# A change to a kernel

A Trainium2 kernel in raw Bass for eight cores. Each change is traced through the code before it is run; then its result is given, and at the end why.

## The inputs

From the reference program:

~~~python
kernel_name = 'mk_sandwich_d1_jaxref_2048_863d0d'
def setup_inputs(seed: int = 0):
    np.random.seed(seed)
    _w = jnp.asarray
    def _L0_attn_setup():
        import jax, jax.numpy as jnp
        import numpy as np
        BATCH, SEQ, D_MODEL, N_HEADS, D_HEAD = (2, 2048, 2048, 16, 128)
        ATTN_SCALE = np.sqrt(D_HEAD).astype(np.float32)
        IGNORE = jnp.float32(-100000.0)
        key = jax.random.key(seed)
        ks = jax.random.split(key, 5)
        init = 1.0 / np.sqrt(D_MODEL)
        return {'x': jax.random.normal(ks[0], (BATCH, SEQ, D_MODEL), jnp.float32), 'W_Q': jax.random.normal(ks[1], (N_HEADS, D_MODEL, D_HEAD), jnp.float32) * init, 'W_K': jax.random.normal(ks[2], (N_HEADS, D_MODEL, D_HEAD), jnp.float32) * init, 'W_V': jax.random.normal(ks[3], (N_HEADS, D_MODEL, D_HEAD), jnp.float32) * init, 'W_O': jax.random.normal(ks[4], (N_HEADS, D_HEAD, D_MODEL), jnp.float32) * init, 'b_Q': jnp.zeros((N_HEADS, D_HEAD), jnp.float32), 'b_K': jnp.zeros((N_HEADS, D_HEAD), jnp.float32), 'b_V': jnp.zeros((N_HEADS, D_HEAD), jnp.float32), 'b_O': jnp.zeros((D_MODEL,), jnp.float32)}
    _L0_attn_in = _L0_attn_setup()
    def _L0_ffn_setup():
        import jax, jax.numpy as jnp
        import numpy as np
        def binarize_weight(w):
            alpha = jnp.mean(jnp.abs(w), axis=tuple(range(1, w.ndim)), keepdims=True)
            bw = jnp.where(w >= 0, 1.0, -1.0) * alpha
            return jax.lax.stop_gradient(bw - w) + w
        key = jax.random.key(seed)
        k1, k2, k3 = jax.random.split(key, 3)
        in_features, out_features = (2048, 2048)
        x = jax.random.normal(k1, (8, 2048, in_features), dtype=jnp.float32)
        std = np.sqrt(2.0 / out_features).astype(np.float32)
        weight = jax.random.normal(k2, (out_features, in_features), dtype=jnp.float32) * std
        bias = jax.random.normal(k3, (out_features,), dtype=jnp.float32) * 0.01
        return {'x': x, 'weight': weight, 'bias': bias}
    _L0_ffn_in = _L0_ffn_setup()
    _d = {
        "L0_attn_x": _L0_attn_in["x"],
        "L0_attn_W_Q": _L0_attn_in["W_Q"],
        "L0_attn_W_K": _L0_attn_in["W_K"],
        "L0_attn_W_V": _L0_attn_in["W_V"],
        "L0_attn_W_O": _L0_attn_in["W_O"],
        "L0_attn_b_Q": _L0_attn_in["b_Q"],
        "L0_attn_b_K": _L0_attn_in["b_K"],
        "L0_attn_b_V": _L0_attn_in["b_V"],
        "L0_attn_b_O": _L0_attn_in["b_O"],
        "L0_ffn_weight": _L0_ffn_in["weight"],
        "L0_ffn_bias": _L0_ffn_in["bias"],
    }
    _x0 = _d["L0_attn_x"]
    _d["L0_attn_x"] = jax.random.normal(jax.random.fold_in(jax.random.key(seed), 1), (8, 2048, 2048), dtype=_x0.dtype)
    del _x0
    return _d
~~~

## The kernel

This version passes the check below. Parts that the changes do not touch are left out, as marked.

~~~python
import math
import numpy as np
import ml_dtypes
import concourse.bass as bass
import concourse.mybir as mybir
from concourse.bass_utils import run_bass_kernel_spmd
F32 = mybir.dt.float32
BF16 = mybir.dt.bfloat16
F8 = mybir.dt.float8e4
AF = mybir.ActivationFunctionType
ALU = mybir.AluOpType
AX = mybir.AxisListType
BF = ml_dtypes.bfloat16
SEQ = 2048
DM = 2048
H = 16
NCH = 16
NT = 16
NG = 4
NPAIR = H // 2
STEPS = 40
NPT = 12
VW = 130
C_ATTN = 1.0 / math.sqrt(128.0)
GBASE = (0, 4, 12, 24)
SIGN_AT = (5, 9, 13, 17, 25, 29, 33, 37)
def place(n):
    h, k = divmod(n, STEPS)
    g = 3 if k >= 24 else 2 if k >= 12 else 1 if k >= 4 else 0
    return h, g, k - GBASE[g]
def fill_groups(h):
    if h == H - 1:
        return [("VB", i) for i in range(4, 16)] + [("P", i) for i in range(4)]
    kn = [("K", i) for i in range(2 if h == 0 else 0, 4)]
    kn += [("Q", 0), ("Q", 1), ("NK", 0), ("Q", 2), ("Q", 3)]
    first = 8 * (h % 2)
    if h == H - 2:
        kn += [("VB", 0), ("VB", 1), ("NQ", 0), ("VB", 2), ("VB", 3)]
    elif h // 2 + 1 < NPAIR:
        v = "VA" if h >= H - 4 else "V"
        kn += [(v, first + i) for i in range(2)] + [("NQ", 0)] + [(v, first + i) for i in range(2, 8)]
    if h == 11:
        kn += [("AL", i) for i in range(4)]
    return kn
COST = {"K": (16, 1.0), "Q": (16, 1.0), "V": (16, 0.5), "VA": (16, 0.26), "VB": (16, 0.26), "NK": (1, 1.5),
        "NQ": (1, 1.5), "AL": (1, 4.0), "P": (16, 1.0)}
def fill_pace(h):
    groups = fill_groups(h)
    split = len(groups)
    if h == H - 1:
        split = 12
# ... lines 52 to 68 left out
SEQ_C = [("P", 1)]
# ... lines 70 to 72 left out
def build_program():
    nc = bass.Bass("TRN2", target_bir_lowering=False)
    x_h = nc.dram_tensor("x", [SEQ, DM], F32, kind="ExternalInput")
    wq_h = nc.dram_tensor("wq", [H, 128, NCH * 128], F32, kind="ExternalInput")
    wk_h = nc.dram_tensor("wk", [H, 128, NCH * 128], F32, kind="ExternalInput")
    wv_h = nc.dram_tensor("wv", [NPAIR, 128, NCH * 256], F32, kind="ExternalInput")
    wo_h = nc.dram_tensor("wo", [H, 128, DM], F32, kind="ExternalInput")
    bqk_h = nc.dram_tensor("bqk", [128, 2 * H], F32, kind="ExternalInput")
    bv_h = nc.dram_tensor("bv", [NPAIR, 256], F32, kind="ExternalInput")
    bo_h = nc.dram_tensor("bo", [DM], F32, kind="ExternalInput")
    fwt_h = nc.dram_tensor("fwt", [DM, DM], F32, kind="ExternalInput")
    fb_h = nc.dram_tensor("fb", [DM], F32, kind="ExternalInput")
    eye_h = nc.dram_tensor("eye", [128, 128], BF16, kind="ExternalInput")
    tri_h = nc.dram_tensor("tri", [128, 128], BF16, kind="ExternalInput")
    onem_h = nc.dram_tensor("onem", [128, 128], BF16, kind="ExternalInput")
    mean_h = nc.dram_tensor("meanw", [128, 128], F32, kind="ExternalInput")
    small_h = nc.dram_tensor("small", [128, 3], F32, kind="ExternalInput")
    out_h = nc.dram_tensor("out", [SEQ, DM], F32, kind="ExternalOutput")
    zs_h = nc.dram_tensor("zs", [SEQ, DM], BF16)
    sg_h = nc.dram_tensor("sg", [NCH, 128, DM], F8)
    R1 = nc.alloc_sbuf_tensor("r1", [128, NCH * SEQ], BF16)
    lnT = R1.rearrange("p (c s) -> p c s", c=NCH)
    R2 = nc.alloc_sbuf_tensor("r2", [128, H * DM], BF16)
    r2f = R2.bitcast(F32)
    xa = [r2f[:, i * DM:(i + 1) * DM] for i in range(4)]
    ln1bf = [R2[:, b:b + DM] for b in (16384, 18432, 28672, 30720)]
    wk0, wq0, wv0 = R2[:, 20480:22528], R2[:, 22528:24576], R2[:, 24576:28672]
    fwst = [r2f[:, i * DM:(i + 1) * DM] for i in range(2)]
    sgn = [R2.bitcast(F8)[:, 16384 + i * DM:16384 + (i + 1) * DM] for i in range(2)]
    bw = R1.bitcast(F8)[:, 0:NCH * DM].rearrange("p (c n) -> p c n", c=NCH)
    r1f = R1.bitcast(F32)
    aacc = r2f[:, 6144:8192]
    WS = nc.alloc_sbuf_tensor("ws", [128, 37504], BF16)
# ... lines 106 to 111 left out
    P = [WS[:, 24704 + i * 512:24704 + (i + 1) * 512] for i in range(NPT)]
# ... lines 113 to 117 left out
    xin = [wsf[:, 0:2048], wsf[:, 2048:4096], r1f[:, 12288:14336], r1f[:, 14336:16384]]
    zT = [WS[:, 8192:10240], WS[:, 10240:12288]]
    s1 = wsf[:, 8192:10240]
    s2 = [wsf[:, 10272:12320], wsf[:, 12352:14400]]
    ln3T = [R1[:, 16384 + i * DM:16384 + (i + 1) * DM] for i in range(2)]
    ln3 = [R1[:, 20480 + i * DM:20480 + (i + 1) * DM] for i in range(2)]
    fbbc, bobc = WS[:, 30848:32896], WS[:, 34944:36992]
    albc = nc.alloc_sbuf_tensor("albc", [128, DM], BF16)
    eye = nc.alloc_sbuf_tensor("eye_sb", [128, 128], BF16)
    tri = nc.alloc_sbuf_tensor("tri_sb", [128, 128], BF16)
    onem = nc.alloc_sbuf_tensor("onem_sb", [128, 128], BF16)
    meanw = nc.alloc_sbuf_tensor("mean_sb", [128, 128], F32)
    bqk = nc.alloc_sbuf_tensor("bqk_sb", [128, 2 * H], F32)
    small = nc.alloc_sbuf_tensor("small_sb", [128, 3], F32)
    eps, tiny, lnc = (small[:, i:i + 1] for i in range(3))
    st6 = [nc.alloc_sbuf_tensor(f"st6_{i}", [128, 24], F32) for i in range(3)]
    mv2 = [nc.alloc_sbuf_tensor(f"mv2_{i}", [128, 2], F32) for i in range(3)]
    rstd = [nc.alloc_sbuf_tensor(f"rstd_{i}", [128, 1], F32) for i in range(3)]
    warm = nc.alloc_sbuf_tensor("warm", [128, 2], F32)
    corr = nc.alloc_sbuf_tensor("corr", [128, 6], F32)
    red = nc.alloc_sbuf_tensor("red", [128, 2], F32)
    gat = nc.alloc_sbuf_tensor("gat", [128, 8], F32)
    mxb = nc.alloc_sbuf_tensor("mxb", [128, 2], F32)
    lgb = nc.alloc_sbuf_tensor("lgb", [128, 4], F32)
    mneg = [nc.alloc_sbuf_tensor(f"mneg_{i}", [128, 1], F32) for i in range(2)]
    rz = [nc.alloc_sbuf_tensor(f"rz_{i}", [128, 2], F32) for i in range(2)]
    sc = [nc.alloc_psum_tensor(f"sc{i}", [128, 512], F32) for i in range(3)]
    zb = [nc.alloc_psum_tensor(f"zb{i}", [128, 512], F32) for i in range(3)]
    fb = [nc.alloc_psum_tensor(f"fb{i}", [128, 512], F32) for i in range(2)]
# ... lines 147 to 149 left out
    ringA = [sc[0], sc[1], fb[0], fb[1]]
    sem = nc.alloc_semaphore
    s_const, s_eye, s_x = sem("const"), sem("eye"), [sem(f"x{i}") for i in range(4)]
    s_x0, s_small, s_warm = sem("x0_left"), sem("small"), sem("warm")
    a_apc = sem("a_apc")
    s_wst, a_cast = [sem(f"wst{i}") for i in range(4)], sem("a_cast")
    s_wk, s_wq, s_wv, s_bv = sem("wk"), sem("wq"), sem("wv"), [sem("bv0"), sem("bv1")]
    s_one = sem("ones")
    s_zw = [sem("zw0"), sem("zw1"), sem("zw2")]
    s_fw, s_sw = [sem("fw0"), sem("fw1")], [sem("sw0"), sem("sw1")]
    s_wo, s_bw = sem("wo"), [sem(f"bw{i}") for i in range(4)]
    s_bo, s_fbb = sem("bo"), sem("fbb")
    s_zt, s_lt = [sem("zt0"), sem("zt1")], [sem("lt0"), sem("lt1")]
    s_xc, s_out = [sem(f"xc{i}") for i in range(4)], [sem("out0"), sem("out1")]
    a_aggr, a_rstd, a_app, a_tr, a_ev = (sem(n) for n in ("a_aggr", "a_rstd", "a_app", "a_tr", "a_ev"))
    k_mm, q_mm, v_mm, nk_mm, nq_mm, al_mm = (sem(n) for n in ("k_mm", "q_mm", "v_mm", "nk_mm", "nq_mm", "al_mm"))
    k_ev, q_ev, v_ev, nk_rd, nq_rd, al_ev = (sem(n) for n in ("k_ev", "q_ev", "v_ev", "nk_rd", "nq_rd", "al_ev"))
    k_sq, q_sq, m_mx, m_neg = sem("k_sq"), sem("q_sq"), sem("m_mx"), sem("m_neg")
    t_sc, t_exp, t_msk, t_av, t_zev = (sem(n) for n in ("t_sc", "t_exp", "t_msk", "t_av", "t_zev"))
    f_abs, f_sgn = sem("f_abs"), sem("f_sgn")
    p_mm, p_ev, p_aggr, p_r2, p_x2, p_ag3, p_r3, p_ln3 = (
        sem(n) for n in ("p_mm", "p_ev", "p_aggr", "p_r2", "p_x2", "p_ag3", "p_r3", "p_ln3"))
    o_mm, o_ev, o_ag4, o_r4, o_cor, o_x3 = (
        sem(n) for n in ("o_mm", "o_ev", "o_ag4", "o_r4", "o_cor", "o_x3"))
    o_cor2, o_fb, o_add = sem("o_cor2"), sem("o_fb"), sem("o_add")
    def freed(h, kind, i):
        return {"K": (k_ev, 4 * (h + 1) + i + 1), "Q": (q_ev, 4 * (h + 1) + i + 1),
                "NK": (nk_rd, h + 2), "NQ": (nq_rd, h + 2),
                "V": (v_ev, 16 * (h // 2 + 1) + i + 1), "AL": (al_ev, i + 1),
                "VA": (v_ev, 16 * (NPAIR - 1) + i + 1), "VB": (v_ev, 16 * NPAIR + i + 1), "P": (p_ev, i + 1),
                "FK": (k_ev, 4 + i + 1)}[kind]
    def msk_done(n):
        h, g, j = place(n)
        return 16 * h + j + 1
# ... lines 184 to 193 left out
    bank_of, before = {}, {}
# ... lines 195 to 201 left out
    bank_c, before_c = {}, {}
    ring_c = [sc[1], sc[2], zb[2], sc[0], zb[0], zb[1], bank_of[(H - 1, "P", 2)], bank_of[(H - 1, "P", 3)]]
    first_c = [(t_exp, H * STEPS - 2), (t_exp, H * STEPS - 1), (t_zev, 8 * H - 2), (t_exp, H * STEPS),
               (t_zev, 8 * H - 1), (t_zev, 8 * H), (p_ev, 3), (p_ev, 4)]
    groups_c = [(kind, i, s) for kind, i in SEQ_C for s in range(4)]
    for m, (kind, i, s) in enumerate(groups_c):
        bank_c[(kind, i, s)] = ring_c[m % 8]
        if m < 8:
            before_c[(kind, i, s)] = first_c[m]
        else:
            pk, pi, ps = groups_c[m - 8]
            before_c[(kind, i, s)] = (p_ev if pk == "P" else o_ev, 4 * pi + ps + 1)
    for s in range(4):
        bank_c[("P", 0, s)] = bank_of[(H - 1, "P", s)]
    def tensor(e):
        def transposes_a(t):
            for half in range(2):
                e.wait_ge((a_app, a_apc)[half], t + 1)
                if t > 1:
                    e.wait_ge(a_ev, 2 * (t - 2) + half + 1)
                for c in range(8):
                    cc = half * 8 + c
                    ins = e.transpose(ta[2 * (t % 2) + half][:, c * 128:(c + 1) * 128],
                                      ln1bf[t % 4][:, cc * 128:(cc + 1) * 128], eye[:])
                ins.then_inc(a_tr, 1)
        def group(kind, i, bank, wk, wq, wv, sq):
            if kind == "K" or kind == "Q" or kind == "FK":
                w = wq if kind == "Q" else wk
                for c in range(NCH):
                    ins = e.matmul(bank[:], w[:, c * 128:(c + 1) * 128], lnT[:, c, i * 512:(i + 1) * 512],
                                   start=(c == 0), stop=(c == NCH - 1))
                    if c == NCH - 1:
                        ins.then_inc(q_mm if kind == "Q" else k_mm, 1)
                    yield
            elif kind == "V":
                for c in range(NCH):
                    ins = e.matmul(bank[:, 0:256], lnT[:, c, i * 128:(i + 1) * 128], wv[:, c * 256:(c + 1) * 256],
                                   start=(c == 0), stop=(c == NCH - 1))
                    if c == NCH - 1:
                        ins.then_inc(v_mm, 1)
                    yield
            elif kind == "VA" or kind == "VB":
                half = 0 if kind == "VA" else 128
                for c in range(NCH):
                    ins = e.matmul(bank[:, 0:128], lnT[:, c, i * 128:(i + 1) * 128],
                                   wv[:, c * 256 + half:c * 256 + half + 128], start=(c == 0), stop=(c == NCH - 1))
                    if c == NCH - 1:
                        ins.then_inc(v_mm, 1)
                    yield
            elif kind == "P":
                for c in range(NCH):
                    ins = e.matmul(bank[:], zT[0][:, c * 128:(c + 1) * 128],
                                   R2[:, c * DM + i * 512:c * DM + (i + 1) * 512], start=(c == 0), stop=(c == NCH - 1))
                    if c == NCH - 1:
                        ins.then_inc(p_mm, 1)
                    yield
            elif kind == "AL":
                e.matmul(bank[:], meanw[:], aacc[:, i * 512:(i + 1) * 512], start=True, stop=True).then_inc(al_mm, 1)
                yield
            else:
                for j in range(4):
                    ins = e.matmul(bank[32 * j:32 * j + 32, :], onem[:, 0:32], sq[:, j * 512:(j + 1) * 512],
                                   start=True, stop=True)
                ins.then_inc(nk_mm if kind == "NK" else nq_mm, 1)
                yield
        def filler():
            for h in range(H):
                for kind, i in fill_groups(h):
# ... lines 270 to 285 left out
                    if kind == "AL":
                        e.wait_ge(f_abs, 4 * NCH)
                    yield from group(kind, i, bank_of[(h, kind, i)], wk1, wq1, wv1, sqb)
        def score(n):
            h, g, j = place(n)
            if n >= 3:
                e.wait_ge(t_exp, n - 2)
            if g == 0 and j == 0:
                e.wait_ge(k_ev, 4 * h + 4)
                e.wait_ge(q_ev, 4 * h + 4)
                if h == 0:
                    e.wait_ge(nq_rd, 1)
            c0 = max(0, j - 4 * g) * 128
            e.matmul(sc[n % 3][:, c0:512], kT[h % 2][:, j * 128:(j + 1) * 128],
                     qT[h % 2][:, g * 512 + c0:(g + 1) * 512], start=True, stop=True).then_inc(t_sc, 1)
        def weigh(n):
            h, g, j = place(n)
# ... lines 303 to 313 left out
            for r in range(r0, 4):
# ... lines 315 to 317 left out
                ins = e.matmul(zb[u % 3][:, (r % 2) * VW:(r % 2) * VW + 129], P[n % NPT][:, r * 128:(r + 1) * 128],
                               V2[(h // 2) % 2][:, j, h % 2, 0:129],
                               start=(j == 0 and r % 2 == 0), stop=(j == 4 * g + r), skip_group_check=True)
            ins.then_inc(t_av, 1)
        e.wait_ge(s_eye, 16)
        for kind, i in order_a:
# ... lines 324 to 365 left out
        def proj(i, s):
            if s == 0:
                e.wait_ge(s_zt[i % 2], 16 * (i // 2 + 1))
            sem_b, v = before_c[("P", i, s)]
            e.wait_ge(sem_b, v)
            for hh in range(H):
                ins = e.matmul(bank_c[("P", i, s)][:], zT[i % 2][:, hh * 128:(hh + 1) * 128],
                               R2[:, hh * DM + s * 512:hh * DM + (s + 1) * 512], start=(hh == 0), stop=(hh == H - 1))
            ins.then_inc(p_mm, 1)
        def ffn(i, s):
            if s == 0:
                e.wait_ge(s_lt[i % 2], 16 * (i // 2 + 1))
            sem_b, v = before_c[("F", i, s)]
            e.wait_ge(sem_b, v)
            for c in range(NCH):
                if i == 0 and s == 0 and c % 4 == 0:
                    e.wait_ge(s_bw[c // 4], 64)
                ins = e.matmul(bank_c[("F", i, s)][:], ln3T[i % 2][:, c * 128:(c + 1) * 128],
                               bw[:, c, s * 512:(s + 1) * 512], start=(c == 0), stop=(c == NCH - 1))
            ins.then_inc(o_mm, 1)
        for kind, i in SEQ_C:
            for s in range(4):
                if kind == "P":
                    proj(i, s)
                else:
                    ffn(i, s)
    def vector(e):
        def stats(src, par):
            for g in range(4):
                e.bn_stats(st6[par][:, 6 * g:6 * g + 6], src[:, 512 * g:512 * (g + 1)])
            e.drain()
            return e.bn_aggr(mv2[par][:], st6[par][:])
        def v_evac(pair, t, bank):
            e.wait_ge(v_mm, 16 * pair + t + 1)
            if t == 0:
                e.wait_ge(s_bv[pair % 2], 16 * (pair // 2 + 1))
                if pair >= 2:
                    e.wait_ge(t_av, (2 * pair - 2) * STEPS)
            e.tensor_tensor(V2[pair % 2][:, t, :, 0:128], bank[:, 0:256].rearrange("p (h e) -> p h e", h=2),
                            bvbc[pair % 2].rearrange("p (h e) -> p h e", h=2), ALU.add).then_inc(v_ev, 1)
        def v_evac_half(t, hh, bank):
            e.wait_ge(v_mm, 16 * (NPAIR - 1 + hh) + t + 1)
            if t == 0 and hh == 0:
                e.wait_ge(s_bv[1], 16 * (NPAIR // 2))
                e.wait_ge(t_av, (H - 4) * STEPS)
            e.tensor_tensor(V2[1][:, t, hh, 0:128], bank[:, 0:128], bvbc[1][:, hh * 128:(hh + 1) * 128],
                            ALU.add).then_inc(v_ev, 1)
        def square(h, which):
            if which == 0:
                e.wait_ge(k_ev, 4 * h + 4)
                if h > 0:
                    e.wait_ge(nq_mm, h)
                e.tensor_mul(sqb, kT[h % 2], kT[h % 2]).then_inc(k_sq, 1)
            else:
                e.wait_ge(q_ev, 4 * h + 4)
                if h > 0:
                    e.wait_ge(nk_mm, h + 1)
                e.tensor_mul(sqb if h > 0 else sqa, qT[h % 2], qT[h % 2]).then_inc(q_sq, 1)
        def norm_max(h, which, bank):
            e.wait_ge(nk_mm if which == 0 else nq_mm, h + 1)
            e.reduce_max(red[:, which:which + 1], bank[:], AX.X).then_inc(nk_rd if which == 0 else nq_rd, 1)
            if which == 1:
                e.wait_ge(nq_rd, h + 1)
# ... lines 429 to 435 left out
                for j in range(1, 4):
                    ins = e.tensor_copy(mxb[32 * j:32 * j + 32, :], mxb[0:32, :])
                ins.then_inc(m_mx, 1)
        def z_evac(h, g, half):
            gi = 4 * h + g
            u = 2 * gi + half
            e.wait_ge(t_av, h * STEPS + GBASE[g] + 4 * g + 2 * half + 2)
            e.reciprocal(rz[half][:].rearrange("p (b e) -> p b e", b=2), zv[u % 3][:, :, 128:129])
            if half == 0 and gi >= 3:
                e.wait_ge(s_zw[gi % 3], 16 * (gi // 3))
            e.drain()
            e.tensor_tensor(zst[gi % 3][:, half * 256:(half + 1) * 256].rearrange("p (b e) -> p b e", b=2),
                            zv[u % 3][:, :, 0:128],
                            rz[half][:].rearrange("p (b e) -> p b e", b=2).to_broadcast([128, 2, 128]),
                            ALU.mult).then_inc(t_zev, 1)
        def sign_abs(c, q):
            cols = slice(q * 512, (q + 1) * 512)
            w = fwst[c % 2][:, cols]
            n = 4 * c + q
            if q == 0:
                e.wait_ge(s_fw[c % 2], 16 * (c // 2 + 1))
                if c >= 2:
                    e.wait_ge(s_sw[c % 2], 16 * (c // 2))
            e.tensor_scalar(sgn[c % 2][:, cols], w, 0.0, 0.5, ALU.is_ge, ALU.subtract, saturate=False).then_inc(f_sgn, 1)
            if c == 0:
                e.scalar_tensor_tensor(aacc[:, cols], w, -1.0, w, ALU.mult, ALU.max).then_inc(f_abs, 1)
            else:
                e.wait_ge(f_sgn, n + 1)
                e.scalar_tensor_tensor(w, w, -1.0, w, ALU.mult, ALU.max)
                e.wait_ge(f_abs, n - 3)
                e.drain()
                e.tensor_tensor(aacc[:, cols], aacc[:, cols], w, ALU.add).then_inc(f_abs, 1)
        def alpha(i, bank):
            e.wait_ge(al_mm, i + 1)
            with nc.allow_low_precision(reason="binarized weight is a bf16 matmul operand"):
                e.tensor_copy(albc[:, i * 512:(i + 1) * 512], bank[:]).then_inc(al_ev, 1)
        def front_evac(i, s):
            e.wait_ge(p_mm, 4 * i + s + 1)
            if s == 0:
                if i == 0:
                    e.wait_ge(s_bo, 16)
                    e.wait_ge(t_av, (H - 2) * STEPS)
                else:
                    e.wait_ge(p_x2, i)
                    e.wait_ge(p_r2, i)
            e.tensor_tensor(s1[:, s * 512:(s + 1) * 512], bank_c[("P", i, s)][:], bobc[:, s * 512:(s + 1) * 512],
                            ALU.add).then_inc(p_ev, 1)
            e.wait_ge(p_ev, 4 * i + s + 1)
            e.bn_stats(st6[0][:, 6 * s:6 * s + 6], s1[:, s * 512:(s + 1) * 512])
            if s == 3:
                e.drain()
                e.bn_aggr(mv2[0][:], st6[0][:]).then_inc(p_aggr, 1)
        e.memset(warm[:, 0:1], 1.0).then_inc(s_warm, 1)
        for i in range(2):
            e.memset(V2[i][:, :, :, 128:129], 1.0).then_inc(s_one, 1)
        def stats_a(t):
# ... lines 492 to 494 left out
            if t == 0:
# ... lines 496 to 501 left out
                e.drain()
                e.bn_aggr(mv2[0][:], st6[0][:]).then_inc(a_aggr, 1)
            else:
                e.wait_ge(s_x[t % 4], 16 * (t // 4 + 1))
                stats(xa[t % 4], t % 3).then_inc(a_aggr, 1)
        def apply_a(t):
            e.drain()
            e.wait_ge(a_rstd, t + 1)
            if t >= 4:
                e.wait_ge(a_tr, 2 * (t - 4) + 1)
            e.tensor_scalar(ln1bf[t % 4][:, 0:1024], xa[t % 4][:, 0:1024], mv2[t % 3][:, 0:1], rstd[t % 3][:, 0:1],
                            ALU.subtract, ALU.mult).then_inc(a_app, 1)
        stats_a(0)
        apply_a(0)
# ... lines 516 to 562 left out
        def front_x2(i):
            xi = xin[i % 4]
            e.wait_ge(p_r2, i + 1)
            e.drain()
            if i >= 4:
                e.wait_ge(o_cor2, i - 3)
            e.tensor_tensor(corr[:, i % 4:i % 4 + 1], mv2[0][:, 0:1], rstd[0][:, 0:1], ALU.mult)
            e.wait_ge(s_xc[i % 4], 16 * (i // 4 + 1))
            e.scalar_tensor_tensor(xi, s1, rstd[0][:, 0:1], xi, ALU.mult, ALU.add).then_inc(p_x2, 1)
            e.wait_ge(p_x2, i + 1)
            if i > 0:
                e.wait_ge(p_r3, i)
                e.wait_ge(p_ln3, i)
            stats(xi, 1).then_inc(p_ag3, 1)
            e.wait_ge(p_ag3, i + 1)
            e.wait_ge(p_r3, i + 1)
            e.scalar_tensor_tensor(corr[:, 5:6], mv2[1][:, 0:1], -1.0, rstd[1][:, 0:1], ALU.mult, ALU.mult).then_inc(o_cor, 1)
        def back_evac(i, s):
            b = i % 2
            e.wait_ge(o_mm, 4 * i + s + 1)
            if s == 0:
                if i == 0:
                    e.wait_ge(s_fbb, 16)
                if i >= 2:
                    e.wait_ge(s_out[b], 16 * (i // 2))
                if i > 0:
                    e.wait_ge(o_r4, i)
            cols = slice(s * 512, (s + 1) * 512)
            e.tensor_tensor(s2[b][:, cols], bank_c[("F", i, s)][:], albc[:, cols], ALU.mult).then_inc(o_ev, 1)
            e.wait_ge(o_ev, 4 * i + s + 1)
            e.tensor_tensor(s2[b][:, cols], s2[b][:, cols], fbbc[:, cols], ALU.add).then_inc(o_fb, 1)
            e.wait_ge(o_fb, 4 * i + s + 1)
            e.bn_stats(st6[2][:, 6 * s:6 * s + 6], s2[b][:, cols])
            if s == 3:
                e.drain()
                e.bn_aggr(mv2[2][:], st6[2][:]).then_inc(o_ag4, 1)
        def back_corr(i):
            e.wait_ge(o_r4, i + 1)
            if i > 0:
                e.wait_ge(o_x3, 4 * i)
            if i == NT - 1:
                for s in range(4):
                    cols = slice(s * 512, (s + 1) * 512)
                    e.scalar_tensor_tensor(s2[i % 2][:, cols], s2[i % 2][:, cols], rstd[2][:, 0:1], xin[i % 4][:, cols],
                                           ALU.mult, ALU.add).then_inc(o_add, 1)
                    if s == 0:
                        shift_corr(i)
            else:
                shift_corr(i)
                e.scalar_tensor_tensor(s2[i % 2], s2[i % 2], rstd[2][:, 0:1], xin[i % 4],
                                       ALU.mult, ALU.add).then_inc(o_add, 4)
        def shift_corr(i):
            e.drain()
            e.scalar_tensor_tensor(corr[:, 4:5], mv2[2][:, 0:1], rstd[2][:, 0:1], corr[:, i % 4:i % 4 + 1],
                                   ALU.mult, ALU.add)
            e.drain()
            e.tensor_scalar(corr[:, 4:5], corr[:, 4:5], -1.0, None, ALU.mult).then_inc(o_cor2, 1)
        front_x2(0)
        for kind, i in SEQ_C:
            for s in range(4):
                if kind == "P":
                    front_evac(i, s)
                else:
                    back_evac(i, s)
            if kind == "P":
                front_x2(i)
            else:
                back_corr(i)
    def scalar(e):
        def rstd_of(par):
            e.activation(rstd[par][:], mv2[par][:, 1:2], AF.Ln, bias=eps, scale=1.0)
            e.drain()
            return e.activation(rstd[par][:], rstd[par][:], AF.Exp, bias=0.0, scale=-0.5)
        def kq_evac(h, kind, i, bank):
            if kind == "K":
                e.wait_ge(k_mm, 4 * h + i + 1)
                e.activation(kT[h % 2][:, i * 512:(i + 1) * 512], bank[:], AF.Identity,
                             bias=bqk[:, H + h:H + h + 1], scale=1.0).then_inc(k_ev, 1)
            else:
                e.wait_ge(q_mm, 4 * h + i + 1)
                e.activation(qT[h % 2][:, i * 512:(i + 1) * 512], bank[:], AF.Identity,
                             bias=bqk[:, h:h + 1], scale=1.0).then_inc(q_ev, 1)
        def bound(h):
            e.wait_ge(m_mx, h + 1)
            e.activation(lgb[:, 0:2], mxb[:], AF.Ln, bias=tiny, scale=1.0)
            e.drain()
            e.activation(lgb[:, 2:3], lgb[:, 0:1], AF.Identity, bias=lnc, scale=0.5)
            e.drain()
            e.activation(lgb[:, 3:4], lgb[:, 1:2], AF.Exp, bias=lgb[:, 2:3], scale=0.5)
            e.drain()
            e.mul(mneg[h % 2][:], lgb[:, 3:4], -1.0).then_inc(m_neg, 1)
        def exponential(n):
            h, g, j = place(n)
            c0 = max(0, j - 4 * g) * 128
            e.wait_ge(t_sc, n + 1)
            if g == 0 and j == 0:
                e.wait_ge(m_neg, h + 1)
            if n >= NPT:
                e.wait_ge(t_av, n - NPT + 1)
            e.activation(P[n % NPT][:, c0:512], sc[n % 3][:, c0:512], AF.Exp, bias=mneg[h % 2][:, 0:1],
                         scale=C_ATTN).then_inc(t_exp, 1)
        def rstd_a(t):
            e.wait_ge(a_aggr, t + 1)
            if t >= 3:
                e.wait_ge(a_app, t - 2)
                e.wait_ge(a_apc, t - 2)
            rstd_of(t % 3).then_inc(a_rstd, 1)
# ... lines 670 to 709 left out
        def front(i):
            e.wait_ge(p_aggr, i + 1)
            if i > 0:
                e.wait_ge(p_x2, i)
            rstd_of(0).then_inc(p_r2, 1)
            e.wait_ge(p_ag3, i + 1)
            if i > 0:
                e.wait_ge(o_cor, i)
            rstd_of(1).then_inc(p_r3, 1)
            e.wait_ge(o_cor, i + 1)
            if i >= 2:
                e.wait_ge(s_lt[i % 2], 16 * (i // 2))
            e.activation(ln3[i % 2], xin[i % 4], AF.Identity, bias=corr[:, 5:6], scale=rstd[1][:, 0:1]).then_inc(p_ln3, 1)
        def back_shift(i):
            e.wait_ge(o_ag4, i + 1)
            if i > 0:
                e.wait_ge(o_add, 4 * i)
            rstd_of(2).then_inc(o_r4, 1)
            e.wait_ge(o_cor2, i + 1)
            if i == NT - 1:
                for s in range(4):
                    cols = slice(s * 512, (s + 1) * 512)
                    e.wait_ge(o_add, 4 * i + s + 1)
                    e.activation(s2[i % 2][:, cols], s2[i % 2][:, cols], AF.Identity, bias=corr[:, 4:5],
                                 scale=1.0).then_inc(o_x3, 1)
            else:
                e.wait_ge(o_add, 4 * i + 4)
                e.activation(s2[i % 2], s2[i % 2], AF.Identity, bias=corr[:, 4:5], scale=1.0).then_inc(o_x3, 4)
        e.wait_ge(v_mm, 16 * (NPAIR + 1))
        front(0)
        for kind, i in SEQ_C:
            if kind == "P":
                front(i)
            else:
                back_shift(i)
    def gpsimd(e):
        def cast(p):
            e.wait_ge(s_wst[p // 2], 16)
            dst = wv0 if p < 4 else wk0 if p < 6 else wq0
            c = (p if p < 4 else p % 2) * 1024
            e.tensor_copy(dst[:, c:c + 1024], wst[p // 2 % 2][:, p % 2 * 1024:p % 2 * 1024 + 1024]).then_inc(a_cast, 1)
        def apply_right(t):
            e.wait_ge(a_rstd, t + 1)
            if t >= 4:
                e.wait_ge(a_tr, 2 * (t - 4) + 2)
            e.tensor_scalar(ln1bf[t % 4][:, 1024:2048], xa[t % 4][:, 1024:2048], mv2[t % 3][:, 0:1], rstd[t % 3][:, 0:1],
                            ALU.subtract, ALU.mult).then_inc(a_apc, 1)
        for t in range(NT):
            if t >= 14:
                e.wait_ge(s_x[t % 4], 16 * (t // 4 + 1))
            if t == 14:
                e.dma_start(wk1, wk_h.ap()[1]).then_inc(s_wk, 16)
            if t == 15:
                e.dma_start(wq1, wq_h.ap()[1]).then_inc(s_wq, 16)
                e.dma_start(wv1, wv_h.ap()[1]).then_inc(s_wv, 16)
            apply_right(t)
            for p in {0: range(4), 4: (4, 5), 5: (6, 7)}.get(t, ()):
                cast(p)
        e.wait_ge(s_const, 16 * 4)
        for h in range(H):
            for k in range(STEPS):
                n = h * STEPS + k
                _, g, j = place(n)
                if j >= 4 * g:
                    r = j - 4 * g
                    e.wait_ge(t_exp, n + 1)
                    blk = P[n % NPT][:, r * 128:(r + 1) * 128]
                    e.tensor_tensor(blk, blk, tri[:], ALU.mult).then_inc(t_msk, 1)
                if k == 23 and h + 2 < H:
                    e.wait_ge(k_mm, 4 * (h + 1) + 4)
                    e.dma_start(wk1, wk_h.ap()[h + 2]).then_inc(s_wk, 16)
                if k == 39 and h + 2 < H:
                    e.wait_ge(q_mm, 4 * (h + 1) + 4)
                    e.dma_start(wq1, wq_h.ap()[h + 2]).then_inc(s_wq, 16)
                if k == 3 and h % 2 == 0 and h >= 2 and h // 2 + 1 < NPAIR:
                    e.wait_ge(v_mm, 16 * (h // 2 + 1))
                    e.dma_start(wv1, wv_h.ap()[h // 2 + 1]).then_inc(s_wv, 16)
                if h == H - 1 and k == 0:
                    e.dma_start(bobc, bo_h.ap().partition_broadcast(128)).then_inc(s_bo, 16)
                    e.wait_ge(nq_mm, H)
                    e.dma_start(fbbc, fb_h.ap().partition_broadcast(128)).then_inc(s_fbb, 16)
                if h == H - 1 and 24 <= k < 32:
                    if k == 24:
                        e.wait_ge(k_mm, 4 * H)
                        e.wait_ge(q_mm, 4 * H)
                        e.wait_ge(v_mm, 16 * (NPAIR + 1))
                    for c in (2 * k - 48, 2 * k - 47):
                        e.dma_start(bw[:, c, :], sg_h.ap()[c]).then_inc(s_bw[c // 4], 16)
                if h in (12, 13) and k in (4, 12, 24, 30):
                    if h == 12 and k == 4:
                        e.wait_ge(al_ev, 4)
                        e.wait_ge(s_sw[0], 16 * 8)
                        e.wait_ge(s_sw[1], 16 * 8)
                    q = (h - 12) * 4 + (4, 12, 24, 30).index(k)
                    for hh in (2 * q, 2 * q + 1):
                        e.dma_start(R2[:, hh * DM:(hh + 1) * DM], wo_h.ap()[hh]).then_inc(s_wo, 16)
    def sync(e):
        def load_bv(pair):
            if pair >= 2:
                e.wait_ge(v_ev, 16 * (pair - 1))
            e.dma_start(bvbc[pair % 2], bv_h.ap()[pair].partition_broadcast(128)).then_inc(s_bv[pair % 2], 16)
        def load_fw(c):
            if c < 2:
                e.wait_ge(a_app, NT)
                e.wait_ge(a_apc, NT)
            else:
                e.wait_ge(f_abs, 4 * (c - 1))
            e.dma_start(fwst[c % 2], fwt_h.ap()[c * 128:(c + 1) * 128, :]).then_inc(s_fw[c % 2], 16)
        def store_sign(c):
            e.wait_ge(f_sgn, 4 * (c + 1))
            e.dma_start(sg_h.ap()[c], sgn[c % 2]).then_inc(s_sw[c % 2], 16)
        e.dma_start(xa[0][:, 0:1024], x_h.ap()[0:128, 0:1024]).then_inc(s_x0, 16)
        e.dma_start(xa[0][:, 1024:2048], x_h.ap()[0:128, 1024:2048]).then_inc(s_x[0], 16)
        e.dma_start(small[:], small_h.ap()).then_inc(s_small, 16)
        e.dma_start(eye[:], eye_h.ap()).then_inc(s_eye, 16)
        def load_weight(p):
            src = (wv_h.ap()[0][:, 0:2048], wv_h.ap()[0][:, 2048:4096], wk_h.ap()[0], wq_h.ap()[0])[p]
            if p >= 2:
                e.wait_ge(a_cast, 2 * (p - 1))
            e.dma_start(wst[p % 2], src).then_inc(s_wst[p], 16)
        load_weight(0)
        load_weight(1)
        for t in range(1, NT):
            if t >= 4:
                e.wait_ge(a_app, t - 3)
                e.wait_ge(a_apc, t - 3)
            e.dma_start(xa[t % 4], x_h.ap()[t * 128:(t + 1) * 128, :]).then_inc(s_x[t % 4], 16)
            if t == 3:
                for dst, src in ((bqk, bqk_h), (tri, tri_h), (onem, onem_h), (meanw, mean_h)):
                    e.dma_start(dst[:], src.ap()).then_inc(s_const, 16)
                load_bv(0)
            if t == 5:
# ... lines 842 to 848 left out
        def load_z(i):
# ... lines 850 to 860 left out
            e.dma_start_transpose(zT[i % 2].rearrange("p (h q) -> p h q", h=H),
                                  zs_h.ap()[i * 128:(i + 1) * 128, :]).then_inc(s_zt[i % 2], 16)
        def turn_ln3(i):
            e.wait_ge(p_ln3, i + 1)
            if i >= 2:
                e.wait_ge(o_mm, 4 * (i - 1))
            e.dma_start_transpose(ln3T[i % 2].rearrange("p (c q) -> p c q", c=NCH), ln3[i % 2]).then_inc(s_lt[i % 2], 16)
        def load_x2(i):
            if i >= 4:
                e.wait_ge(o_x3, 4 * (i - 3))
            elif i == 0:
                e.wait_ge(k_mm, 4 * H)
                e.wait_ge(q_mm, 4 * H)
            else:
                e.wait_ge(v_mm, 16 * (NPAIR + 1))
            e.dma_start(xin[i % 4], x_h.ap()[i * 128:(i + 1) * 128, :]).then_inc(s_xc[i % 4], 16)
        def store_out(i):
            if i == NT - 1:
                for s in range(4):
                    cols = slice(s * 512, (s + 1) * 512)
                    e.wait_ge(o_x3, 4 * i + s + 1)
                    e.dma_start(out_h.ap()[i * 128:(i + 1) * 128, cols], s2[i % 2][:, cols]).then_inc(s_out[i % 2], 16)
            else:
                e.wait_ge(o_x3, 4 * i + 4)
                e.dma_start(out_h.ap()[i * 128:(i + 1) * 128, :], s2[i % 2]).then_inc(s_out[i % 2], 16)
        for h in range(H):
            for g in range(NG):
# ... lines 888 to 891 left out
                if 1 <= h <= 8 and g in (1, 3):
                    c = 2 * (h - 1) + g // 2
                    store_sign(c)
                    if c + 2 < NCH:
                        load_fw(c + 2)
                if h % 2 == 0 and g == 0 and 2 <= h // 2 + 1 < NPAIR:
                    load_bv(h // 2 + 1)
                if h == H - 2 and g == 3:
                    load_x2(0)
                if h == H - 1 and g == 0:
                    load_z(0)
                if h == H - 1 and g == 1:
                    load_z(1)
                if h == H - 1 and g == 2:
# ... lines 906 to 928 left out
_B = 8
_nc_cache = {}
def _get_nc():
    if 0 not in _nc_cache:
        _nc_cache[0] = build_program()
    return _nc_cache[0]
def _chunks(w):
    n, d, m = w.shape
    return np.ascontiguousarray(w.reshape(n, d // 128, 128, m).transpose(0, 2, 1, 3)).reshape(n, 128, -1)
# ... lines 938 to 960 left out
        meanw=np.full((128, 128), 2.0 / DM, np.float32),
# ... lines 962 to 968 left out
~~~

## The check

Each version is built for the chip and then run in the instruction-level simulator with its race detector on. The run must end, and the outputs must be finite and agree with the reference within bounds. A version can fail by a data race, a semaphore race, a deadlock, NaN or inf, wrong values, a read of memory that it has not written, or a refusal by the build. The simulator fills memory that was never written with NaN and refuses most reads of bytes that still belong to an earlier tile.

## Change 1, to the kernel above

~~~diff
--- before.py
+++ after.py
@@ -40,7 +40,7 @@
         v = "VA" if h >= H - 4 else "V"
         kn += [(v, first + i) for i in range(2)] + [("NQ", 0)] + [(v, first + i) for i in range(2, 8)]
     if h == 11:
-        kn += [("AL", i) for i in range(4)]
+        kn += [("AL", 0)]
     return kn
 COST = {"K": (16, 1.0), "Q": (16, 1.0), "V": (16, 0.5), "VA": (16, 0.26), "VB": (16, 0.26), "NK": (1, 1.5),
         "NQ": (1, 1.5), "AL": (1, 4.0), "P": (16, 1.0)}
@@ -90,6 +90,7 @@
     out_h = nc.dram_tensor("out", [SEQ, DM], F32, kind="ExternalOutput")
     zs_h = nc.dram_tensor("zs", [SEQ, DM], BF16)
     sg_h = nc.dram_tensor("sg", [NCH, 128, DM], F8)
+    al_h = nc.dram_tensor("al", [DM], BF16)
     R1 = nc.alloc_sbuf_tensor("r1", [128, NCH * SEQ], BF16)
     lnT = R1.rearrange("p (c s) -> p c s", c=NCH)
     R2 = nc.alloc_sbuf_tensor("r2", [128, H * DM], BF16)
@@ -130,7 +131,8 @@
     bqk = nc.alloc_sbuf_tensor("bqk_sb", [128, 2 * H], F32)
     small = nc.alloc_sbuf_tensor("small_sb", [128, 3], F32)
     eps, tiny, lnc = (small[:, i:i + 1] for i in range(3))
-    st6 = [nc.alloc_sbuf_tensor(f"st6_{i}", [128, 24], F32) for i in range(3)]
+    st6 = [nc.alloc_sbuf_tensor(f"st6_{i}", [128, 30 if i == 2 else 24], F32) for i in range(3)]
+    fin = nc.alloc_sbuf_tensor("fin", [128, 2], F32)
     mv2 = [nc.alloc_sbuf_tensor(f"mv2_{i}", [128, 2], F32) for i in range(3)]
     rstd = [nc.alloc_sbuf_tensor(f"rstd_{i}", [128, 1], F32) for i in range(3)]
     warm = nc.alloc_sbuf_tensor("warm", [128, 2], F32)
@@ -155,6 +157,7 @@
     s_wst, a_cast = [sem(f"wst{i}") for i in range(4)], sem("a_cast")
     s_wk, s_wq, s_wv, s_bv = sem("wk"), sem("wq"), sem("wv"), [sem("bv0"), sem("bv1")]
     s_one = sem("ones")
+    s_alq, s_alb = sem("alpha_out"), sem("alpha_in")
     s_zw = [sem("zw0"), sem("zw1"), sem("zw2")]
     s_fw, s_sw = [sem("fw0"), sem("fw1")], [sem("sw0"), sem("sw1")]
     s_wo, s_bw = sem("wo"), [sem(f"bw{i}") for i in range(4)]
@@ -172,6 +175,7 @@
     o_mm, o_ev, o_ag4, o_r4, o_cor, o_x3 = (
         sem(n) for n in ("o_mm", "o_ev", "o_ag4", "o_r4", "o_cor", "o_x3"))
     o_cor2, o_fb, o_add = sem("o_cor2"), sem("o_fb"), sem("o_add")
+    e_nc, e_xs, e_nm, e_cen, e_cen3 = sem("e_nc"), sem("e_xs"), sem("e_nm"), sem("e_cen"), sem("e_cen3")
     def freed(h, kind, i):
         return {"K": (k_ev, 4 * (h + 1) + i + 1), "Q": (q_ev, 4 * (h + 1) + i + 1),
                 "NK": (nk_rd, h + 2), "NQ": (nq_rd, h + 2),
@@ -211,8 +215,13 @@
         else:
             pk, pi, ps = groups_c[m - 8]
             before_c[(kind, i, s)] = (p_ev if pk == "P" else o_ev, 4 * pi + ps + 1)
+    bank_c[("F", 15, 4)], before_c[("F", 15, 4)] = ring_c[len(groups_c) % 8], (o_ev, 4 * 14 + 1)
     for s in range(4):
         bank_c[("P", 0, s)] = bank_of[(H - 1, "P", s)]
+    def f_cols(i, s):
+        if i == NT - 1 and s >= 3:
+            return (1536, 1792) if s == 3 else (1792, 2048)
+        return s * 512, (s + 1) * 512
     def tensor(e):
         def transposes_a(t):
             for half in range(2):
@@ -256,7 +265,10 @@
                         ins.then_inc(p_mm, 1)
                     yield
             elif kind == "AL":
-                e.matmul(bank[:], meanw[:], aacc[:, i * 512:(i + 1) * 512], start=True, stop=True).then_inc(al_mm, 1)
+                for j in range(4):
+                    ins = e.matmul(bank[32 * j:32 * j + 32, :], meanw[:, 0:32], aacc[:, j * 512:(j + 1) * 512],
+                                   start=True, stop=True)
+                ins.then_inc(al_mm, 1)
                 yield
             else:
                 for j in range(4):
@@ -377,11 +389,12 @@
                 e.wait_ge(s_lt[i % 2], 16 * (i // 2 + 1))
             sem_b, v = before_c[("F", i, s)]
             e.wait_ge(sem_b, v)
+            c0, c1 = f_cols(i, s)
             for c in range(NCH):
                 if i == 0 and s == 0 and c % 4 == 0:
                     e.wait_ge(s_bw[c // 4], 64)
-                ins = e.matmul(bank_c[("F", i, s)][:], ln3T[i % 2][:, c * 128:(c + 1) * 128],
-                               bw[:, c, s * 512:(s + 1) * 512], start=(c == 0), stop=(c == NCH - 1))
+                ins = e.matmul(bank_c[("F", i, s)][:, 0:c1 - c0], ln3T[i % 2][:, c * 128:(c + 1) * 128],
+                               bw[:, c, c0:c1], start=(c == 0), stop=(c == NCH - 1))
             ins.then_inc(o_mm, 1)
         for kind, i in SEQ_C:
             for s in range(4):
@@ -389,6 +402,7 @@
                     proj(i, s)
                 else:
                     ffn(i, s)
+        ffn(NT - 1, 4)
     def vector(e):
         def stats(src, par):
             for g in range(4):
@@ -468,7 +482,7 @@
         def alpha(i, bank):
             e.wait_ge(al_mm, i + 1)
             with nc.allow_low_precision(reason="binarized weight is a bf16 matmul operand"):
-                e.tensor_copy(albc[:, i * 512:(i + 1) * 512], bank[:]).then_inc(al_ev, 1)
+                e.tensor_copy(albc[:, 0:512], bank[:]).then_inc(al_ev, 1)
         def front_evac(i, s):
             e.wait_ge(p_mm, 4 * i + s + 1)
             if s == 0:
@@ -567,6 +581,9 @@
             if i >= 4:
                 e.wait_ge(o_cor2, i - 3)
             e.tensor_tensor(corr[:, i % 4:i % 4 + 1], mv2[0][:, 0:1], rstd[0][:, 0:1], ALU.mult)
+            if i == NT - 1:
+                e.drain()
+                e.tensor_scalar(fin[:, 0:1], corr[:, i % 4:i % 4 + 1], -1.0, None, ALU.mult).then_inc(e_nc, 1)
             e.wait_ge(s_xc[i % 4], 16 * (i // 4 + 1))
             e.scalar_tensor_tensor(xi, s1, rstd[0][:, 0:1], xi, ALU.mult, ALU.add).then_inc(p_x2, 1)
             e.wait_ge(p_x2, i + 1)
@@ -583,34 +600,45 @@
             if s == 0:
                 if i == 0:
                     e.wait_ge(s_fbb, 16)
+                    e.wait_ge(s_alb, 16)
                 if i >= 2:
                     e.wait_ge(s_out[b], 16 * (i // 2))
                 if i > 0:
                     e.wait_ge(o_r4, i)
-            cols = slice(s * 512, (s + 1) * 512)
-            e.tensor_tensor(s2[b][:, cols], bank_c[("F", i, s)][:], albc[:, cols], ALU.mult).then_inc(o_ev, 1)
+            c0, c1 = f_cols(i, s)
+            cols = slice(c0, c1)
+            e.tensor_tensor(s2[b][:, cols], bank_c[("F", i, s)][:, 0:c1 - c0], albc[:, cols], ALU.mult).then_inc(o_ev, 1)
             e.wait_ge(o_ev, 4 * i + s + 1)
             e.tensor_tensor(s2[b][:, cols], s2[b][:, cols], fbbc[:, cols], ALU.add).then_inc(o_fb, 1)
             e.wait_ge(o_fb, 4 * i + s + 1)
             e.bn_stats(st6[2][:, 6 * s:6 * s + 6], s2[b][:, cols])
-            if s == 3:
+            if s == (4 if i == NT - 1 else 3):
                 e.drain()
-                e.bn_aggr(mv2[2][:], st6[2][:]).then_inc(o_ag4, 1)
+                e.bn_aggr(mv2[2][:], st6[2][:, 0:6 * s + 6]).then_inc(o_ag4, 1)
         def back_corr(i):
             e.wait_ge(o_r4, i + 1)
             if i > 0:
                 e.wait_ge(o_x3, 4 * i)
-            if i == NT - 1:
-                for s in range(4):
-                    cols = slice(s * 512, (s + 1) * 512)
-                    e.scalar_tensor_tensor(s2[i % 2][:, cols], s2[i % 2][:, cols], rstd[2][:, 0:1], xin[i % 4][:, cols],
-                                           ALU.mult, ALU.add).then_inc(o_add, 1)
-                    if s == 0:
-                        shift_corr(i)
-            else:
-                shift_corr(i)
-                e.scalar_tensor_tensor(s2[i % 2], s2[i % 2], rstd[2][:, 0:1], xin[i % 4],
-                                       ALU.mult, ALU.add).then_inc(o_add, 4)
+            shift_corr(i)
+            e.scalar_tensor_tensor(s2[i % 2], s2[i % 2], rstd[2][:, 0:1], xin[i % 4],
+                                   ALU.mult, ALU.add).then_inc(o_add, 4)
+        def last_tile():
+            b, xl = (NT - 1) % 2, xin[(NT - 1) % 4]
+            e.wait_ge(o_ag4, NT)
+            e.tensor_scalar(fin[:, 1:2], mv2[2][:, 0:1], -1.0, None, ALU.mult).then_inc(e_nm, 1)
+            for s in range(3):
+                cols = slice(s * 512, (s + 1) * 512)
+                e.tensor_scalar(s2[b][:, cols], s2[b][:, cols], mv2[2][:, 0:1], None, ALU.subtract).then_inc(e_cen, 1)
+            e.wait_ge(o_r4, NT)
+            e.wait_ge(e_xs, 1)
+            for s in range(4):
+                cols = slice(s * 512, (s + 1) * 512)
+                if s < 3:
+                    e.wait_ge(e_cen, s + 1)
+                else:
+                    e.wait_ge(e_cen3, 1)
+                e.scalar_tensor_tensor(s2[b][:, cols], s2[b][:, cols], rstd[2][:, 0:1], xl[:, cols],
+                                       ALU.mult, ALU.add).then_inc(o_add, 1)
         def shift_corr(i):
             e.drain()
             e.scalar_tensor_tensor(corr[:, 4:5], mv2[2][:, 0:1], rstd[2][:, 0:1], corr[:, i % 4:i % 4 + 1],
@@ -626,8 +654,10 @@
                     back_evac(i, s)
             if kind == "P":
                 front_x2(i)
-            else:
+            elif i < NT - 1:
                 back_corr(i)
+        back_evac(NT - 1, 4)
+        last_tile()
     def scalar(e):
         def rstd_of(par):
             e.activation(rstd[par][:], mv2[par][:, 1:2], AF.Ln, bias=eps, scale=1.0)
@@ -720,21 +750,23 @@
             if i >= 2:
                 e.wait_ge(s_lt[i % 2], 16 * (i // 2))
             e.activation(ln3[i % 2], xin[i % 4], AF.Identity, bias=corr[:, 5:6], scale=rstd[1][:, 0:1]).then_inc(p_ln3, 1)
+            if i == NT - 1:
+                e.wait_ge(e_nc, 1)
+                e.wait_ge(p_ln3, NT)
+                e.activation(xin[i % 4], xin[i % 4], AF.Identity, bias=fin[:, 0:1], scale=1.0).then_inc(e_xs, 1)
         def back_shift(i):
             e.wait_ge(o_ag4, i + 1)
             if i > 0:
                 e.wait_ge(o_add, 4 * i)
             rstd_of(2).then_inc(o_r4, 1)
+            if i == NT - 1:
+                e.wait_ge(e_nm, 1)
+                e.activation(s2[i % 2][:, 1536:2048], s2[i % 2][:, 1536:2048], AF.Identity, bias=fin[:, 1:2],
+                             scale=1.0).then_inc(e_cen3, 1)
+                return
             e.wait_ge(o_cor2, i + 1)
-            if i == NT - 1:
-                for s in range(4):
-                    cols = slice(s * 512, (s + 1) * 512)
-                    e.wait_ge(o_add, 4 * i + s + 1)
-                    e.activation(s2[i % 2][:, cols], s2[i % 2][:, cols], AF.Identity, bias=corr[:, 4:5],
-                                 scale=1.0).then_inc(o_x3, 1)
-            else:
-                e.wait_ge(o_add, 4 * i + 4)
-                e.activation(s2[i % 2], s2[i % 2], AF.Identity, bias=corr[:, 4:5], scale=1.0).then_inc(o_x3, 4)
+            e.wait_ge(o_add, 4 * i + 4)
+            e.activation(s2[i % 2], s2[i % 2], AF.Identity, bias=corr[:, 4:5], scale=1.0).then_inc(o_x3, 4)
         e.wait_ge(v_mm, 16 * (NPAIR + 1))
         front(0)
         for kind, i in SEQ_C:
@@ -797,7 +829,7 @@
                         e.dma_start(bw[:, c, :], sg_h.ap()[c]).then_inc(s_bw[c // 4], 16)
                 if h in (12, 13) and k in (4, 12, 24, 30):
                     if h == 12 and k == 4:
-                        e.wait_ge(al_ev, 4)
+                        e.wait_ge(al_ev, 1)
                         e.wait_ge(s_sw[0], 16 * 8)
                         e.wait_ge(s_sw[1], 16 * 8)
                     q = (h - 12) * 4 + (4, 12, 24, 30).index(k)
@@ -878,7 +910,7 @@
             if i == NT - 1:
                 for s in range(4):
                     cols = slice(s * 512, (s + 1) * 512)
-                    e.wait_ge(o_x3, 4 * i + s + 1)
+                    e.wait_ge(o_add, 4 * i + s + 1)
                     e.dma_start(out_h.ap()[i * 128:(i + 1) * 128, cols], s2[i % 2][:, cols]).then_inc(s_out[i % 2], 16)
             else:
                 e.wait_ge(o_x3, 4 * i + 4)
@@ -896,6 +928,13 @@
                         load_fw(c + 2)
                 if h % 2 == 0 and g == 0 and 2 <= h // 2 + 1 < NPAIR:
                     load_bv(h // 2 + 1)
+                if h == 12 and g == 1:
+                    e.wait_ge(al_ev, 1)
+                    for j in range(4):
+                        e.dma_start(al_h.ap()[512 * j:512 * (j + 1)], albc[32 * j:32 * j + 1, 0:512]).then_inc(s_alq, 16)
+                if h == 12 and g == 2:
+                    e.wait_ge(s_alq, 16 * 4)
+                    e.dma_start(albc[:], al_h.ap().partition_broadcast(128)).then_inc(s_alb, 16)
                 if h == H - 2 and g == 3:
                     load_x2(0)
                 if h == H - 1 and g == 0:
~~~

### Trace

1. Hunks in order.
 - `fill_groups(11)`: one `AL` instead of four. New DRAM tensor `al_h` [2048] bf16.
 - `st6[2]` becomes 30 columns; new `fin` [128,2]; seven new semaphores.
 - `("F",15,4)` gets a bank and a wait; `f_cols` splits the last 512 columns of tile 15 into 256+256.
 - The AL group is now four 32-column matmuls into the quadrants of one bank; `alpha` writes `albc[:, 0:512]`.
 - `ffn`/`back_evac` use `f_cols`, and a fifth call is added for tile 15.
 - `front_x2(15)` writes `fin[:,0:1]`; `front(15)` shifts `xin[3]` in place.
 - `back_corr(15)` is replaced by `last_tile`; `back_shift(15)` centres columns 1536:2048; `store_out(15)` waits on `o_add`.
 - gpsimd waits `al_ev` 1; sync sends albc rows to `al_h` and broadcasts them back.

2. AL arithmetic. Matmul j writes `bank[32*j:32*j+32, :]` from `meanw[:, 0:32]` and `aacc[:, j*512:(j+1)*512]`. Does the start flag of j=1 disturb j=0? The Trainium skill's PSUM page gives the cleared region as the bank times the quadrants written, and the outputs lie in quadrants 0 to 3, so each is separate. Output is 512 fp32, one bank. `al_mm` is on the fourth; matmuls complete in program order, so `al_mm>=1` covers all four. `meanw` is constant, so 32 columns give the same mean as 128 did.

3. Bank ring. One AL shortens the filler sequence by three and may swap the two fb banks afterwards. The code filling `bank_of` and `before` is left out; `ring_c` takes `bank_of[(H-1,"P",2)]` and `P,3` by name with `p_ev` 3 and 4, so the phase-C side follows a swap. The vector loop that calls `alpha` is also left out; no verdict can rest on it.

4. Alpha path. `alpha(0)` puts columns 512j.. in partitions 32j of `albc[:, 0:512]`, `al_ev`=1. Sync waits that, then four DMAs copy `albc[32*j:32*j+1, 0:512]` to `al_h.ap()[512*j:512*(j+1)]`: 512 elements on both sides, shapes [1,512] and [512]. Whether the builder accepts the differing rank is not shown; the element order is the same. Then `e.wait_ge(s_alq, 16 * 4)`: four DMAs share a semaphore, but only the full total 64 is awaited, so no partial count is trusted. The broadcast into `albc[:]` follows; it overwrites bytes whose readers (the four DMAs) and writer (`alpha`) have finished. First reader is `back_evac(0,0)`, after `e.wait_ge(s_alb, 16)`.

5. Does sync stall there? AL needs `f_abs` 64; the last `load_fw` is issued at h=7, and the last `store_sign` at h=8, both before h=12 in sync's order. AL is filler of head 11. Gpsimd's `al_ev` 1 is reached by the same increment, and the overwriting of `aacc` (R2 columns 12288:16384) by `wo` follows it. No cycle appears.

6. Space: R1 and R2 131072, WS 75008, albc 4096, the three 128-wide bf16 constants 768, meanw 512, bqk 128: 211584 bytes. Small tiles before: 12+288+24+12+8+24+8+32+8+16+8+16=456, making 212040. Adding 24 and 8 gives 212072, below about 212,800 (about 208 KiB). With each small tile rounded up to 32 bytes: 211584+832+64=212480, still below. Unprinted lines between the allocations could add more; none is visible. Semaphores stay near 100.

7. Bank for `("F",15,4)`. With P 1..15 and F 0..15 there are 31·4=124 groups; 124%8=4 gives zb[0]. The previous holder is m=116, step 0 of the second-last entry. The added wait is `(o_ev, 57)`, that of F14's step 0. The rest of SEQ_C is left out, but the wait fits an order ending F14, F15. F15's own steps use ring slots 0 to 3, so zb[0] is not theirs.

8. Counts for tile 15. `o_mm` goes 61..65; `back_evac(15,4)` waits 65, then `o_ev` 65 and `o_fb` 65. `s=3` reads `[:, 0:256]` into 1536:1792, `s=4` into 1792:2048. `bn_stats` fills st6 columns 0:30, then `drain`, then `bn_aggr` over 30 columns; all five records are written. Records now cover 512,512,512,256,256 elements. Does the aggregate weigh by count? The Trainium skill does not say; a six-wide record ordinarily carries counts. This remains a small value risk in one tile.

9. `front_x2(15)`: corr[:,3] is written, `e.drain()`, then fin[:,0] = -corr, `e_nc`. Scalar `front(15)` waits `e_nc` 1 and `p_ln3` 16 and rewrites `xin[3]`. Could vector still be reading xin[3] for stats? `front(15)` has already passed `p_ag3` 16, raised by the aggregate behind a drain; `p_x2` precedes that. The ln3 reader is covered by the `p_ln3` wait. Vector reaches `e_nc` after `p_r2` 16, issued earlier in the same `front`, and `o_cor2` 12, raised by vector's own earlier `shift_corr`; no deadlock.

10. `last_tile`: `o_ag4` 16, fin[:,1] = -mean, `e_nm`. Vector subtracts the mean from columns 0:1536, with `e_cen` 1..3. Scalar waits `o_ag4` 16, `o_add` 60 (back_corr 0..14 give 15·4), raises `o_r4` 16, waits `e_nm`, shifts 1536:2048, `e_cen3`. The two engines touch disjoint columns of s2[1]; earlier s2 writes and `bn_stats` reads are behind `o_ag4` with its drain. fin columns 0 and 1 are disjoint bytes. Then `o_r4` 16, `e_xs` 1, per-slice `e_cen` or `e_cen3` precede each multiply-add. Nothing overwrites rstd[2] afterwards.

11. Removed waits. `back_corr(15)` waited `o_x3` 60 to protect corr[:,4:5], which tile 15 no longer writes. `o_cor2` ends at 15; readers need at most 15 (`back_shift(14)`). `o_x3` ends at 60; the visible largest wait is `store_out(14)`, exactly 60. The kernel's tail is unseen. `store_out(15)` waits `o_add` 61..64, one per slice, and s2 is final then. The `o_r4` wait in `back_evac(15,0)` stays.

12. Value: old result is s2·r + x2 − (mean·r + corr); new is (s2 − mean)·r + (x2 − corr). Equal. ln3 and its statistics use x2 before the shift, as needed.

13. Weighing: no printed line leaves an access unordered or a count unreachable. The riskiest new access is the in-place rewrite of `xin[3]`, closed by `e.wait_ge(p_ln3, NT)` together with the `p_ag3` wait before it and `e.wait_ge(e_xs, 1)` after it. The remaining doubts are the [512] against [1,512] DMA and the unequal statistics records. The forecast is a pass.

Verdict before the run: it passes the check (chance of passing: 83 in 100).

### Result

The version read memory that it had not written, or went out of bounds.

~~~text
RuntimeError: Attempt to read data for sbuf tensor st6_2 (id: 18) accessed memory that's partially uninitialized
~~~

## Trying a fix

The message says that a read of `st6_2` met bytes only partly written. The change allocates `st6[2]` with 30 columns instead of 24, for the fifth record of tile 15. The helper `stats` also uses this tensor: `stats_a(t)` calls it with `t % 3`, so t = 2 selects it. Its loop of four `bn_stats` writes columns 0:24, but `e.bn_aggr(mv2[par][:], st6[par][:])` takes the whole tensor. Columns 24:30 are first written by `back_evac(15, 4)`, long afterwards. The widened allocation set this off; the slice added in `back_evac` bounded only one of the two readers. The repair must bound the read in `stats` to its four records. Narrowing the tensor would lose the fifth record. The other printed whole-tensor reads use `st6[0]`, still 24 columns.

~~~diff
--- before.py
+++ after.py
@@ -409,5 +409,5 @@
                 e.bn_stats(st6[par][:, 6 * g:6 * g + 6], src[:, 512 * g:512 * (g + 1)])
             e.drain()
-            return e.bn_aggr(mv2[par][:], st6[par][:])
+            return e.bn_aggr(mv2[par][:], st6[par][:, 0:24])
         def v_evac(pair, t, bank):
             e.wait_ge(v_mm, 16 * pair + t + 1)
~~~

Each aggregate in `stats` now reads exactly the 24 columns that its four `bn_stats` wrote, whatever the width of the tensor. Counts, waits and space stay as they were. The run stopped early, so later parts of the change are untested: the alpha round trip through `al_h`, the five records of unequal length in tile 15, and the in-place shift of `xin[3]`. Their printed orders look closed, so a pass is likely. Chance of passing: 88 in 100.

The patched version passed the check.

The patched version passes, which confirms that the aggregate in `stats` was the fault: it now reads the four records that the helper writes. The patch cures it, adds no wait and gives up no part of the change. The one-line patch was the only edit to the failing version, and the alpha round trip, the five unequal records and the shift of `xin[3]` passed with it, though it was not run on a chip.

## Why change 1 failed

The deciding rule is the check's: an SBUF read like this `bn_aggr`'s that covers bytes never written is refused, and the simulator does not ask whether the rest of the range is valid. Before the change all three record buffers had 24 columns, so a read with `[:]` covered exactly the four records.

By the code a chip would also aggregate a fifth record that no printed line had yet written, for t = 2, 5, 8, 11 and 14, so mean and variance could depend on leftover bytes.

The trace in hindsight. No step visited the unchanged reader of the resized buffer. Step 1 noted "`st6[2]` becomes 30 columns", and step 8 then tested only the changed user, `back_evac`, concluding "all five records are written". That holds for tile 15 at the end, but it was taken as settling the buffer.

Step 9 touched the statistics of `xin[3]`, which use par 1, and did not ask which other par values occur. The call with `t % 3` and the width taken from the allocation were both printed, so the mismatch was visible before the run.

Step 13 weighed order and counts but omitted unwritten bytes, and its forecast of a pass was false. Its two remaining doubts were not where the failure lay. The failing version was built before it ran, so the build had accepted the [512] against [1,512] DMA. The run stopped in the first phase, before that DMA or the unequal records were reached; the patched version keeps both, and the rewrite of `xin[3]` that step 13 called riskiest, and passed. The space total in step 6 holds on a recount of the printed allocations.

To carry over. When a change enlarges a buffer, find every read whose extent comes from the allocation, as with `[:]`, run any index expression that selects the buffer (here `t % 3`) through its values, and compare the columns read with those written before the read.
